# Batched multi-head graph attention with layer norm, adjacency bias and residual

A Trainium2 kernel in raw Bass, and a series of changes to it. Each change is traced through the code, then its result is given.

The kernel works through 32 batches as a software pipeline: each `Slot` finishes the batch before, runs attention for the current one and projects the next, in 16 steps that every engine walks through in its own order. PE does the transposes, projections, scores and value products. Activation takes the high halves and exponentials, Vector the logits, statistics and low halves, Pool the layer norm and splits, and SP the loads, stores, stacking copies and transposes. Most buffers have two halves chosen by batch or chunk parity, and the PSUM banks are reused from step to step. All ordering between engines comes from semaphores whose wait values are mostly computed from the batch number, head and chunk.

## The inputs

The reference program's inputs, by name, type and shape:

~~~text
x: float32 [32, 256, 512]
adj: float32 [32, 256, 256]
L0_gnn_Wq: float32 [512, 512]
L0_gnn_Wk: float32 [512, 512]
L0_gnn_Wv: float32 [512, 512]
L0_gnn_Wo: float32 [512, 512]
~~~

## The kernel

This version passes the check below. Parts that the changes do not touch are left out, as marked.

~~~python
import concourse.bass as bass
from concourse import mybir
from contextlib import ExitStack
F32 = mybir.dt.float32
F16 = mybir.dt.float16
I32 = mybir.dt.int32
ACT = mybir.ActivationFunctionType
ALU = mybir.AluOpType
AX = mybir.AxisListType
NB, N, D, H = 32, 256, 512, 16
HD = D // H
P = 128
NU = N // P
NC = D // P
HC = P // HD
NK = 3
EPS = 1e-5
H_UP = 10
W_UP = 14
DOWN = 2.0 ** -19
UP = H_UP + W_UP - 19
K_UP = 16.0 * D ** -0.5
K_SUM_DOWN = 1.0 / N
XJ = (0, 2)
YJ = tuple(j for j in range(HC) if j not in XJ)
NX, NY = len(XJ), len(YJ)
S_OF = (0, 1, 2) * 5 + (1,)
JOBS = ("q01", "q23", "k01", "k23", "o0", "o1", "v0", "v1")
NJ = len(JOBS)
class Slot:
    def __init__(self, i, off, prev, cur, nxt):
        self.i, self.off = i, off
        self.prev, self.cur, self.nxt = prev, cur, nxt
        self.first = i == 0 and off == -1 if isinstance(i, int) else False
    def batch(self, d):
        return 2 * self.i + (self.off + d)
    def par(self, d):
        return (self.off + d) % 2
    def half(self, d):
        return self.i + (self.off + d) // 2
    def has(self, d):
        return {-1: self.prev, 0: self.cur, 1: self.nxt}[d]
    def uses(self, j):
        return self.prev if j in (4, 5) else self.nxt
def emit(nc, x_d, adj_d, wq_d, wk_d, wv_d, wo_d, out_d):
# ... lines 46 to 49 left out
    with ctx:
        def sb(name, shape, dt=F32):
            return ctx.enter_context(nc.sbuf_tensor(name, shape, dt))
        def sem(name):
            return ctx.enter_context(nc.semaphore(name))
# ... lines 55 to 89 left out
        k_diag = sb("k_diag", [P, NC, HC], F16)
        q_stack = sb("q_stack", [NK * HD, 2, HC, NC, N], F16)
        k_stack = sb("k_stack", [NK * HD, 2, HC, NC, N], F16)
        v_sb = sb("v_sb", [P, 2, NU, D])
        logits = sb("logits", [P, 4, NU, N])
# ... lines 95 to 97 left out
        some_qk = sb("some_qk", [P, 2, NU, H])
        some = sb("some", [P, NU, HC])
        recip = sb("recip", [P, NU, HC])
        norm = sb("norm", [P, 2, NU, P])
        norm_t = sb("norm_t", [P, N])
        o_norm = sb("o_norm", [P, 2, N])
        probs_t = sb("probs_t", [P, 2, NY, NU, N])
        p16 = sb("p16", [P, NX, 2, NU * N], F16)
        pt16 = sb("pt16", [P, 2, NX, 4 * NU, P], F16)
        v16 = sb("v16", [P, 2, 2, NX, NU, NC, HD], F16)
        o_hi = sb("o_hi", [P, 2, NC, N], F16)
        o_lo = sb("o_lo", [P, 2, NC, N], F16)
        ps = ctx.enter_context(nc.psum_tensor("ps", [P, 8, 512], F32))
        S_BANK, PT_BANK, PV_BANK, PJ_BANK, AUX_BANK = 0, 3, 4, 5, 7
        W_BANKS, TOP_COL = 4, P
        def max_bank(w):
            return PV_BANK if w < 3 else AUX_BANK
        w_in = [sem(f"w_in{w}") for w in range(4)]
        x_in = [sem(f"x_in{i}") for i in range(2)]
        adj_in = [sem(f"adj_in{i}") for i in range(2)]
        xres_in = [sem(f"xres_in{i}") for i in range(2)]
        out_done = [sem(f"out_done{i}") for i in range(2)]
        q_stacked = sem("q_stacked")
        k_stacked = [sem(f"k_stacked{j}") for j in range(HC)]
        consts_set = sem("consts_set")
        ident_set = sem("ident_set")
        consts_dve = sem("consts_dve")
# ... lines 125 to 157 left out
        rows_tested = sem("rows_tested")
        norm_step = sem("norm_step")
        norm_ready = sem("norm_ready")
        norm_turned = sem("norm_turned")
        norm_taken = sem("norm_taken")
        o_ready = sem("o_ready")
        o_hi_ready = sem("o_hi_ready")
        o_split = sem("o_split")
        def need(eng, s, value):
            if isinstance(value, int) and value <= 0:
                return
            eng.wait_ge(s, value)
        def by_dma(h):
            return NX * (h // HC) + XJ.index(h % HC)
        def by_pe(h):
            return NY * (h // HC) + YJ.index(h % HC)
        def turned_before(t, d, h):
            if h % HC in XJ:
                return p_split, NC * NX * t.batch(d) + by_dma(h) - NX + 1
            return pt_full, NC * NY * t.batch(d) + by_pe(h) - NY + 1
        def bank_user_before(h):
            heads = [g for g in range(h - H, h) if S_OF[g % H] == S_OF[h]]
            return heads[-1]
        def pj_full_at(t, j):
            return NJ * t.batch(1) + (j + 1)
        def pj_taken_at(t, j):
            return (NJ // 2) * t.batch(1) + (j // 2 + 1)
        def full_step(t, j):
            if t.nxt:
                return 3 if j == 3 and not t.prev else 1
            return {4: 5, 5: 3}[j]
        def taken_step(t, j):
            if t.nxt:
                return 2 if j in (2, 3) and not t.prev else 1
            return 4
        def bank_free_at(t, j):
            return pj_taken_at(t, j) - (1 if t.nxt else 3)
        def aux_at(t, k):
            return 3 * t.batch(1) + (k + 3)
        def head(t, s):
            d = s // H
            return (d, s % H) if t.has(d) else (None, None)
        def turn_h_steps(t):
            return (9, 12) if t.first else (7, 10) if t is second else (6, 9)
        def round_h_steps(t):
            return (9, 12) if t.first else (8, 11) if t is second else (7, 10)
        def take_h_steps(t):
            return (9, 12) if t.first or t is second else (8, 12)
        def residual_steps(t):
            return (10, 12) if t is last else (11, 13)
        WO_STEP = 7
        first = Slot(0, -1, False, False, True)
        second = Slot(0, 0, False, True, True)
        def pair(i):
            a = Slot(i, 1, True, True, True)
            return a, Slot(i, 2, True, True, True)
        last = Slot(0, NB - 1, True, True, False)
        tail = Slot(0, NB, True, False, False)
        LOOPS = (NB - 2) // 2
        def run(eng, slot):
            slot(first)
            slot(second)
            for i in range(LOOPS):
                for t in pair(i):
                    slot(t)
            slot(last)
            slot(tail)
        block = ctx.enter_context(nc.Block())
        @block.sync
        def _(sp):
            def load_w(w, w_d):
                sp.dma_start(w_nat[:, w], w_d.rearrange("(o p) k -> p o k", p=P)).then_inc(w_in[w], 16)
            sp.dma_start(xs[:, 0], xv[0]).then_inc(x_in[0], 16)
            load_w(0, wq_d)
            load_w(1, wk_d)
            load_w(2, wv_d)
            sp.dma_start(xs[:, 1], xv[1]).then_inc(x_in[1], 16)
            sp.dma_start(adj_raw[:, 0], av[0]).then_inc(adj_in[0], 16)
            load_w(3, wo_d)
            for i in range(2):
                sp.sem_inc(out_done[i], 16 * NU)
            def stack(t, dst, blk, part, j, signal):
                sp.dma_start(dst[HD * blk:HD * blk + HD, t.par(1), j],
                             part[HD * j:HD * j + HD]).then_inc(signal, 16)
            def turn(t, h):
                if not t.cur or h < 0 or h % HC not in XJ:
                    return
                c, k = h // HC, XJ.index(h % HC)
                sp.wait_ge(p_split, NC * NX * t.batch(0) + by_dma(h) + 1)
                need(sp, pv_done, NC * t.batch(0) + (c - 1))
                sp.dma_start_transpose(pt16[:, c % 2, k], p16[:, k].rearrange("p l n -> p (l n)"))\
                  .then_inc(pt16_in[c % 2][k], 16)
            def slot(t):
                for s in range(H):
                    turn(t, s - 1)
                    if s == 0 and t.nxt:
                        sp.wait_ge(xn_ready, NU * t.batch(2))
                        sp.dma_start(xs[:, t.par(3)], xv[wrap(t, 3)]).then_inc(x_in[t.par(3)], 16)
                        need(sp, adj_scaled, t.batch(1))
                        need(sp, adj_checked, t.batch(1))
                        sp.dma_start(adj_raw[:, t.par(2)], av[wrap(t, 2)]).then_inc(adj_in[t.par(2)], 16)
                    if s == 0 and t.cur:
                        sp.wait_ge(out_done[t.par(0)], 16 * NU * t.half(0) + 16 * NU)
                        sp.dma_start(x_res[:, t.par(0)], xv[t.batch(0)]).then_inc(xres_in[t.par(0)], 16)
                    if s in (5, 6) and t.nxt:
                        if s == 5:
                            need(sp, scores_ready, H * t.batch(0))
                        sp.wait_ge(pj_hi, 4 * t.batch(1) + 2)
                        for j in range(HC):
                            stack(t, q_stack, s - 5, q_hi, j, q_stacked)
                    if s == 7 and t.nxt:
                        for g in range(2):
                            sp.wait_ge(pj_taken[g], pj_taken_at(t, g))
                        for j in range(HC):
                            stack(t, q_stack, 2, q_lo, j, q_stacked)
                    if s in (9, 11) and t.nxt:
                        sp.wait_ge(pj_hi, 4 * t.batch(1) + 4)
                        for j in (s - 9, s - 8):
                            for blk in (0, 2):
                                stack(t, k_stack, blk, k_hi, j, k_stacked[j])
                    if s in (10, 12) and t.nxt:
                        for g in range(2):
                            sp.wait_ge(pj_taken[g], pj_taken_at(t, 2 + g))
                        for j in (s - 10, s - 9):
                            stack(t, k_stack, 1, k_lo, j, k_stacked[j])
                    if s in (14, 15) and t.prev:
                        u = s - 14
                        sp.wait_ge(pj_taken[u], pj_taken_at(t, 4 + u))
                        sp.dma_start(ov[t.batch(-1)][:, u, :], x_res[:, t.par(-1), u, :])\
                          .then_inc(out_done[t.par(-1)], 16)
            def wrap(t, d):
                b = t.batch(d)
                return b % NB
            run(sp, slot)
            for i in range(2):
                sp.wait_ge(out_done[i], 16 * NU * (NB // 2 + 1))
                sp.wait_ge(x_in[i], 16 * (NB // 2 + 1))
                sp.wait_ge(adj_in[i], 16 * (NB // 2 + (i == 0)))
        @block.gpsimd
        def _(pool):
            g = nc.gpsimd
            g.memset(ident[:], 0.0).then_inc(consts_set, 1)
            g.memset(minus_half[:], -0.5).then_inc(consts_set, 1)
            pool.wait_ge(consts_set, 2)
            g.affine_select(out=ident[:], in_=ident[:], compare_op=ALU.not_equal, fill=1.0, base=0,
                            pattern=[[-1, P]], channel_multiplier=1).then_inc(ident_set, 1)
            pool.wait_ge(ident_set, 1)
            g.memset(ones_row[:], 1.0).then_inc(ones_set, 1)
            def layernorm(t, d):
                pool.wait_ge(ln_stats, NU * (t.batch(d) + 1))
                g.tensor_tensor(rstd[:], var_s[:], minus_half[:], ALU.pow).then_inc(rstd_ready, 1)
                pool.wait_ge(rstd_ready, t.batch(d) + 1)
                if d == 2:
                    pool.wait_ge(aux_full, aux_at(t, 1) - 3 if not t.first else 2)
                for u in range(NU):
                    g.tensor_scalar(xn[:, u, :], xs[:, t.par(d), u, :], neg_mean[:, u:u + 1],
                                    rstd[:, u:u + 1], ALU.add, ALU.mult).then_inc(xn_ready, 1)
            layernorm(first, 1)
            def scale_adj(t):
                pool.wait_ge(adj_in[t.par(1)], 16 * t.half(1) + 16)
                need(pool, logits_ready, NU * H * t.batch(0))
                g.tensor_scalar(adj_s[:, t.par(1)], adj_raw[:, t.par(1)], adj_scale[:, 0:1], 1.0,
                                ALU.mult, ALU.mult).then_inc(adj_scaled, 1)
            def split_probs(t, s):
                d, h = head(t, s)
                if d is None or h % HC not in XJ:
                    return
                k = XJ.index(h % HC)
                pool.wait_ge(p_hi, NC * NX * t.batch(d) + by_dma(h) + 1)
                g.tensor_tensor(p16[:, k, 1], probs[:, h % 4].rearrange("p u n -> p (u n)"), p16[:, k, 0],
                                ALU.subtract).then_inc(p_split, 1)
            def spread_norm(t, c):
                pool.wait_ge(norm_step, 2 * (NC * t.batch(0) + c) + 2)
                need(pool, norm_turned, NC * t.batch(0) + (c - 1))
                wide = [P, NU, HC, HD]
                g.tensor_tensor(norm[:, c % 2].rearrange("p u (j d) -> p u j d", j=HC),
                                recip[:].unsqueeze(3).broadcast_to(wide), some[:].unsqueeze(3).broadcast_to(wide),
                                ALU.mult).then_inc(norm_ready, 1)
            def take_o(t, d, c):
                pool.wait_ge(o_hi_ready, NC * t.batch(d) + (c + 1))
                g.tensor_tensor(o_lo[:, t.par(d), c, :], o_norm[:, c % 2], o_hi[:, t.par(d), c, :],
                                ALU.subtract).then_inc(o_split, 1)
            def split_v(t):
                for u in range(NU):
                    pool.wait_ge(pj_taken[u], (NJ // 2) * (t.batch(0) + 1))
                need(pool, pv_done, NC * (t.batch(0) - 1) + 1)
                for k, j in enumerate(XJ):
                    v_of = v_sb[:, t.par(0)].rearrange("p u (c j d) -> p u c j d", c=NC, j=HC)[:, :, :, j, :]
                    n = 2 * NX * t.batch(0) + 2 * k
                    g.tensor_scalar(v16[:, t.par(0), 0, k], v_of, 1.0, 1.0, ALU.mult, ALU.mult).then_inc(v16_ready, 1)
                    pool.wait_ge(v16_ready, n + 1)
                    g.tensor_tensor(v16[:, t.par(0), 1, k], v_of, v16[:, t.par(0), 0, k], ALU.subtract)\
                     .then_inc(v16_ready, 1)
            def slot(t):
                if t.first:
                    pool.wait_ge(scales_ready, 2)
                for s in range(H):
                    if s == 0 and t.nxt:
                        scale_adj(t)
                    if s % 4 == 3 and t.cur:
                        spread_norm(t, s // 4)
                    split_probs(t, s)
                    if s == 1 and t.cur:
                        split_v(t)
                    if s == 2 and t.nxt:
                        layernorm(t, 2)
                    if s in (2, 6) and t.prev:
                        take_o(t, -1, NC - 2 + s // 4)
                    if s in (10, 14) and t.cur:
                        take_o(t, 0, s // 4 - 2)
                    if s == 10 and t.nxt:
                        pool.wait_ge(pj_hi, 4 * t.batch(1) + 4)
                        g.tensor_tensor(k_diag[:], k_sum[:].unsqueeze(2).broadcast_to([P, NC, HC]),
                                        head_mask[:].unsqueeze(1).broadcast_to([P, NC, HC]), ALU.mult)\
                         .then_inc(k_diag_ready, 1)
            run(pool, slot)
        @block.scalar
        def _(act):
            a = nc.scalar
            def take_weights(w):
                act.wait_ge(scales_ready, w + 1)
                for kc in range(NC):
                    take_weight(w, kc, kc % W_BANKS)
            def take_weight(w, kc, bank):
                act.wait_ge(wt_ready, NC * w + kc + 1)
                a.activation(w_hi[:, w, kc, :], ps[:, bank, :], ACT.Copy, scale=w_scale[:, w:w + 1])\
                 .then_inc(wt_hi_taken, 1)
            def take_h(t, d, k, full):
                act.wait_ge(aux_full, full)
                a.activation(ht_hi[:, t.par(d), 2 * k:2 * k + 2, :],
                             ps[:, AUX_BANK, :].rearrange("p (c n) -> p c n", c=2), ACT.Relu)\
                 .then_inc(aux_hi, 1)
            take_h(first, 1, 0, 1)
            take_weights(0)
            take_h(first, 1, 1, 2)
            take_weights(1)
            def exp_rows(t, s):
                d, h = head(t, s)
                if d is None:
                    return
                need(act, *turned_before(t, d, h))
                for u in range(NU):
                    act.wait_ge(logits_ready, NU * H * t.batch(d) + (NU * h + u + 1))
# ... lines 401 to 422 left out
            def take_norm(t, d, c):
                act.wait_ge(norm_turned, NC * t.batch(d) + (c + 1))
                need(act, o_ready, NC * t.batch(d) + c)
                a.activation(norm_t[:], ps[:, PV_BANK, N:2 * N], ACT.Copy).then_inc(norm_taken, 1)
            def take_o(t, d, c):
                act.wait_ge(o_ready, NC * t.batch(d) + (c + 1))
                if c == 0:
                    act.wait_ge(pj_full, NJ * t.batch(d) + 6)
                a.activation(o_hi[:, t.par(d), c, :], o_norm[:, c % 2], ACT.Copy).then_inc(o_hi_ready, 1)
# ... lines 432 to 448 left out
            def take_v(t, d, u):
                act.wait_ge(pj_full, NJ * t.batch(d) + (7 + u))
                if u == 0:
                    need(act, pv_done, NC * t.batch(d - 1))
                a.activation(v_sb[:, t.par(d), u, :], ps[:, PJ_BANK + u, :], ACT.Copy, scale=DOWN)\
                 .then_inc(pj_taken[u], 1)
            def slot(t):
                for s in range(H):
                    if s == 1 and t.prev:
                        take_norm(t, -1, NC - 1)
                    if s % 4 == 1 and s >= 5 and t.cur:
                        take_norm(t, 0, s // 4 - 1)
                    if t.nxt:
                        if s in (2, 4):
                            take_q(t, s // 2 - 1)
                        if s in (6, 8):
                            take_k(t, s // 2 - 3)
                    if s in (1, 5) and t.prev:
                        take_o(t, -1, NC - 2 + s // 4)
                    if s in (9, 13) and t.cur:
                        take_o(t, 0, s // 4 - 2)
                    if s == 0 and t.cur:
                        take_v(t, 0, 1)
                    if t.nxt:
                        if s in round_h_steps(t):
                            k = round_h_steps(t).index(s)
                            take_h(t, 2, k, aux_at(t, k))
                        if s == 14:
                            take_v(t, 1, 0)
                    if t.first and s == 8:
                        take_weights(2)
                    if t is second and s - 1 in range(WO_STEP, WO_STEP + NC):
                        kc = s - 1 - WO_STEP
                        take_weight(3, kc, PJ_BANK + kc % 2)
                    exp_rows(t, s + 2)
                    round_probs(t, s + 1)
                    take_probs_t(t, s - 1)
            run(act, slot)
        @block.vector
        def _(dve):
# ... lines 489 to 493 left out
            for j in range(HC):
                v.memset(head_mask[HD * j:HD * j + HD, j:j + 1], K_SUM_DOWN).then_inc(consts_dve, 1)
            dve.wait_ge(consts_dve, 3 + HC)
            def ln_statistics(t, d, u):
                if u == 0:
                    dve.wait_ge(x_in[t.par(d)], 16 * t.half(d) + 16)
                v.bn_stats(stats[:, u, :], xs[:, t.par(d), u, :]).then_inc(stat_step, 1)
            def ln_mean_var(t, d):
                step = 2 * NU * t.batch(d)
                for u in range(NU):
                    dve.wait_ge(stat_step, step + (u + 1))
                    v.bn_aggr(mean_var[:, u, :], stats[:, u, :]).then_inc(stat_step, 1)
                dve.wait_ge(stat_step, step + 2 * NU)
                v.tensor_scalar(neg_mean[:], mean_var[:, :, 0], -1.0, None, ALU.mult).then_inc(ln_stats, 1)
                v.tensor_scalar(var_s[:], mean_var[:, :, 1], EPS, 2.0 ** (-2 * H_UP), ALU.add, ALU.mult)\
                 .then_inc(ln_stats, 1)
            def weight_max(w):
                dve.wait_ge(w_in[w], 16)
                v.tensor_reduce(out=w_max[:, w:w + 1], in_=w_nat[:, w].rearrange("p o k -> p (o k)"),
                                axis=AX.X, op=ALU.max, apply_absolute_value=True).then_inc(w_max_found, 1)
            def weight_row_max(w):
                dve.wait_ge(w_row_turned, w + 1)
                v.reduce_max(w_row_max[0:1, w:w + 1], ps[0:1, max_bank(w), 0:P], AX.X).then_inc(w_row_max_found, 1)
            def weight_scale(w):
                one, step = slice(w, w + 1), 3 * w
                dve.wait_ge(w_top_found, w + 1)
                v.tensor_scalar(w_top[:, one], ps[:, max_bank(w), TOP_COL + w:TOP_COL + w + 1],
                                2.0 ** (-20 if w < 2 else -60), None, ALU.max).then_inc(scale_step, 1)
                dve.wait_ge(scale_step, step + 1)
                v.tensor_scalar(w_pow[:, one].bitcast(I32), w_top[:, one].bitcast(I32), 0x7F800000, None,
# ... lines 524 to 527 left out
                if w == 1:
                    v.tensor_scalar(sigma[:], w_pow[:, 0:1], w_pow[:, 1:2], 2.0 ** -(2 * UP + 4),
                                    ALU.mult, ALU.mult)
                    v.tensor_scalar(adj_scale[:], w_inv[:, 0:1], w_inv[:, 1:2], -2.0 * 2.0 ** (2 * UP + 4),
                                    ALU.mult, ALU.mult)
                if w == 3:
                    v.tensor_scalar(out_scale[:], w_pow[:, 2:3], w_pow[:, 3:4], 2.0 ** -(UP + W_UP),
                                    ALU.mult, ALU.mult)
                v.tensor_tensor(w_scale[:, one], w_inv[:, one], w_up[:, one], ALU.mult)\
                 .then_inc(scales_ready, 1)
            def weight_rest(w):
                dve.wait_ge(scales_ready, w + 1)
                for kc in range(NC):
                    weight_chunk_rest(w, kc, kc % W_BANKS)
            def weight_chunk_rest(w, kc, bank):
                dve.wait_ge(wt_hi_taken, NC * w + kc + 1)
                v.scalar_tensor_tensor(out=w_lo[:, w, kc, :], in0=ps[:, bank, :],
                                       scalar=w_scale[:, w:w + 1], in1=w_hi[:, w, kc, :],
                                       op0=ALU.mult, op1=ALU.subtract).then_inc(wt_taken, 1)
            def take_h(t, d, k, n_hi):
                dve.wait_ge(aux_hi, n_hi)
                two = ps[:, AUX_BANK, :].rearrange("p (c n) -> p c n", c=2)
                v.scalar_tensor_tensor(out=ht_lo[:, t.par(d), 2 * k:2 * k + 2, :], in0=two, scalar=0.0,
                                       in1=ht_hi[:, t.par(d), 2 * k:2 * k + 2, :],
                                       op0=ALU.max, op1=ALU.subtract).then_inc(aux_taken, 1)
            for u in range(NU):
                ln_statistics(first, 1, u)
            ln_mean_var(first, 1)
            weight_max(0)
            weight_row_max(0)
            weight_scale(0)
            take_h(first, 1, 0, 1)
            weight_max(1)
            weight_row_max(1)
            weight_rest(0)
            take_h(first, 1, 1, 2)
            weight_scale(1)
            weight_rest(1)
            def logit_rows(t, s):
                d, h = head(t, s)
                if d is None:
                    return
                dve.wait_ge(scores_ready, H * t.batch(d) + (h + 1))
                if h == 0:
                    dve.wait_ge(adj_scaled, t.batch(d) + 1)
                need(dve, probs_ready, H * t.batch(d) + (h - 3))
                for u in range(NU):
                    v.tensor_tensor_reduce(out=logits[:, h % 4, u, :], in0=ps[:, S_BANK + S_OF[h], N * u:N * u + N],
                                           in1=adj_s[:, t.par(d), u, :], scale=sigma[:, 0:1], scalar=3e38,
                                           op0=ALU.add, op1=ALU.min,
                                           accum_out=row_min[:, t.par(d), u, h:h + 1]).then_inc(logits_ready, 1)
            def invert(t, d, c):
                if c == 0:
                    dve.wait_ge(rows_tested, 2 * (t.batch(d) + 1))
                dve.wait_ge(probs_ready, H * t.batch(d) + HC * (c + 1))
                need(dve, norm_ready, NC * t.batch(d) + c)
                hs = slice(HC * c, HC * c + HC)
                v.reciprocal(recip[:], row_sum[:, t.par(d), :, hs]).then_inc(norm_step, 1)
                v.scalar_tensor_tensor(out=some[:], in0=row_min[:, t.par(d), :, hs], scalar=0.0,
                                       in1=some_qk[:, t.par(d), :, hs], op0=ALU.not_equal, op1=ALU.max)\
                 .then_inc(norm_step, 1)
            def take_o(t, d, c):
                dve.wait_ge(norm_taken, NC * t.batch(d) + (c + 1))
                dve.wait_ge(pv_done, NC * t.batch(d) + (c + 1))
                need(dve, o_split, NC * t.batch(d) + (c - 1))
                v.tensor_tensor(o_norm[:, c % 2], ps[:, PV_BANK, 0:N], norm_t[:], ALU.mult).then_inc(o_ready, 1)
            def take_qk(t, j):
                dve.wait_ge(pj_hi, 4 * t.batch(1) + (j + 1))
                g = j % 2
                hi, lo = (q_hi, q_lo) if j < 2 else (k_hi, k_lo)
                v.scalar_tensor_tensor(out=lo[:, 2 * g:2 * g + 2, :].rearrange("p c n -> p (c n)"),
                                       in0=ps[:, PJ_BANK + g, :], scalar=-DOWN if j < 2 else DOWN,
                                       in1=hi[:, 2 * g:2 * g + 2, :].rearrange("p c n -> p (c n)"),
                                       op0=ALU.mult, op1=ALU.subtract).then_inc(pj_taken[g], taken_step(t, j))
            def check_adj(t):
                dve.wait_ge(adj_in[t.par(1)], 16 * t.half(1) + 16)
                v.tensor_reduce(out=adj_max[:, t.par(1), :], in_=adj_raw[:, t.par(1)], axis=AX.X, op=ALU.max,
                                apply_absolute_value=True).then_inc(adj_checked, 1)
            def test_rows(t):
                dve.wait_ge(aux_full, aux_at(t, 2))
                dve.wait_ge(adj_checked, t.batch(1) + 1)
                v.scalar_tensor_tensor(out=some_qk[:, t.par(1)],
                                       in0=ps[:, AUX_BANK, 0:NU * H].rearrange("p (u h) -> p u h", u=NU),
                                       scalar=0.0,
                                       in1=adj_max[:, t.par(1), :].unsqueeze(2).broadcast_to([P, NU, H]),
                                       op0=ALU.not_equal, op1=ALU.max).then_inc(rows_tested, 1)
                dve.wait_ge(rows_tested, 2 * t.batch(1) + 1)
                dve.sem_inc(aux_taken, 1)
                v.tensor_scalar(some_qk[:, t.par(1)], some_qk[:, t.par(1)], 0.0, None, ALU.not_equal)\
                 .then_inc(rows_tested, 1)
            def residual(t, u):
                dve.wait_ge(pj_full, pj_full_at(t, 4 + u))
                dve.wait_ge(xres_in[t.par(-1)], 16 * t.half(-1) + 16)
                v.scalar_tensor_tensor(out=x_res[:, t.par(-1), u, :], in0=ps[:, PJ_BANK + u, :],
                                       scalar=out_scale[:, 0:1], in1=x_res[:, t.par(-1), u, :],
                                       op0=ALU.mult, op1=ALU.add).then_inc(pj_taken[u], taken_step(t, 4 + u))
            def slot(t):
                for s in range(H):
                    logit_rows(t, s + 3)
                    if s % 4 == 2 and t.cur:
                        invert(t, 0, s // 4)
                    if s == 3 and t.prev:
                        take_o(t, -1, NC - 1)
                    if s % 4 == 3 and s >= 4 and t.cur:
                        take_o(t, 0, s // 4 - 1)
                    if t.nxt:
                        if s == (5 if t.first else 0):
                            ln_statistics(t, 2, 0)
                        if s == (5 if t.first else 1):
                            ln_statistics(t, 2, 1)
                            ln_mean_var(t, 2)
                        if s in (3, 5, 7, 9):
                            take_qk(t, (s - 3) // 2)
                        if s == (10 if t.first else 4):
                            check_adj(t)
                        if s in take_h_steps(t):
                            k = take_h_steps(t).index(s)
                            take_h(t, 2, k, 2 * t.batch(2) + (k + 1))
                        if s == 14:
                            test_rows(t)
                    if t.prev and s in residual_steps(t):
                        residual(t, residual_steps(t).index(s))
                    if t.first:
                        if s == 3:
                            weight_max(2)
                        if s == 6:
                            weight_row_max(2)
                        if s == 7:
                            weight_scale(2)
                        if s == 8:
                            weight_rest(2)
                    if t is second:
                        if s == 2:
                            weight_max(3)
                        if s == 5:
                            weight_row_max(3)
                        if s == 6:
                            weight_scale(3)
                        if s - 1 in range(WO_STEP, WO_STEP + NC):
                            kc = s - 1 - WO_STEP
                            weight_chunk_rest(3, kc, PJ_BANK + kc % 2)
            run(dve, slot)
        @block.tensor
        def _(pe):
# ... lines 672 to 689 left out
            def turn_max(w):
                pe.wait_ge(w_max_found, w + 1)
                need(pe, scale_step, 3 * w)
                if w == 3:
                    pe.wait_ge(aux_taken, aux_at(first, 2))
                tr(ps[0:1, max_bank(w), 0:P], w_max[:, w:w + 1], ident[:]).then_inc(w_row_turned, 1)
            def spread_max(w):
                pe.wait_ge(ones_set, 1)
                pe.wait_ge(w_row_max_found, w + 1)
                mm(ps[:, max_bank(w), TOP_COL + w:TOP_COL + w + 1], ones_row[:], w_row_max[0:1, w:w + 1],
                   start=True, stop=True).then_inc(w_top_found, 1)
            def turn_last_weights(kc):
                if kc < 2:
                    pe.wait_ge(pj_taken[kc], bank_free_at(second, 4 + kc))
                else:
                    pe.wait_ge(wt_taken, NC * 3 + kc - 1)
                for o in range(NC):
                    m = tr(ps[:, PJ_BANK + kc % 2, P * o:P * o + P], w_nat[:, 3, o, P * kc:P * kc + P], ident[:])
                m.then_inc(wt_ready, 1)
# ... lines 709 to 717 left out
            THREE = ((0, 0), (0, 1), (1, 0))
            W = (w_hi, w_lo)
            HT = (ht_hi, ht_lo)
            O = (o_hi, o_lo)
# ... lines 722 to 743 left out
            def project_last(t, d, c):
                pe.wait_ge(o_split, NC * t.batch(d) + (c + 1))
                for u in range(NU):
                    if c == 0:
                        pe.wait_ge(pj_taken[u], bank_free_at(tail, 4 + u))
                    for k, (a, b) in enumerate(THREE):
                        m = mm(ps[:, PJ_BANK + u, :], O[a][:, t.par(d), c, P * u:P * u + P], W[b][:, 3, c, :],
                               start=(c == 0 and k == 0), stop=(c == NC - 1 and k == len(THREE) - 1))
                    if c == NC - 1:
                        m.then_inc(pj_full, full_step(tail, 4 + u))
            def project(t, s):
                j, part = s // 2, s % 2
                if not t.uses(j) or t is tail:
                    return
                if part == 0:
                    need(pe, pj_taken[j % 2], bank_free_at(t, j))
                    if j == 0:
                        pe.wait_ge(aux_taken, 2 if t.first else aux_at(t, 1) - 3)
                    if j == 4:
                        pe.wait_ge(o_split, NC * t.batch(0))
                    if t.first and j in (0, 2, 6):
                        pe.wait_ge(wt_taken, NC * (1 + {0: 0, 2: 1, 6: 2}[j]))
                    if t is second and j in (6, 7):
                        pe.wait_ge(wt_taken, NC * 3 + NC - 7 + j)
                products = part_products(t, j)
                half = len(products) // 2
                for o, l, r, start, stop in products[half * part:half * part + half]:
                    m = mm(o, l, r, start=start, stop=stop)
                if part == 1:
                    m.then_inc(pj_full, full_step(t, j))
            def scores(t, s):
                d, h = head(t, s)
                if d is None:
                    return
                c, j = h // HC, h % HC
                if h == 0:
                    pe.wait_ge(q_stacked, 16 * NK * HC * (t.batch(d) + 1))
                if h < HC:
                    pe.wait_ge(k_stacked[j], 16 * NK * (t.batch(d) + 1))
                need(pe, logits_ready, NU * (H * t.batch(d) + bank_user_before(h) + 1))
                for u in range(NU):
                    m = mm(ps[:, S_BANK + S_OF[h], N * u:N * u + N], q_stack[:, t.par(d), j, c, P * u:P * u + P],
                           k_stack[:, t.par(d), j, c, :], start=True, stop=True)
                m.then_inc(scores_ready, 1)
            def turn_probs(t, s):
                d, h = head(t, s)
                if d is None or h % HC not in YJ:
                    return
                pe.wait_ge(probs_ready, H * t.batch(d) + (h + 1))
                n = by_pe(h)
                need(pe, pt_taken, NC * NY * t.batch(d) + n)
                for mh in range(NU):
                    for u in range(NU):
                        m = tr(ps[:, PT_BANK, N * mh + P * u:N * mh + P * u + P],
                               probs[:, h % 4, u, P * mh:P * mh + P], ident[:])
                m.then_inc(pt_full, 1)
            def turn_norm(t, d, c):
                pe.wait_ge(norm_ready, NC * t.batch(d) + (c + 1))
                need(pe, o_ready, NC * t.batch(d) + c)
                if t is second and c == 0:
                    pe.wait_ge(scale_step, 3 * 2 + 1)
                for u in range(NU):
                    m = tr(ps[:, PV_BANK, N + P * u:N + P * u + P],
                           norm[:, c % 2, u, :], ident[:])
                m.then_inc(norm_turned, 1)
            def values(t, d, c):
                for k in range(NX):
                    pe.wait_ge(pt16_in[c % 2][k], 16 * (2 * t.batch(d) + (c // 2 + 1)))
                pe.wait_ge(pt_taken, NC * NY * t.batch(d) + NY * (c + 1))
                pe.wait_ge(norm_taken, NC * t.batch(d) + (c + 1))
                if c == 0:
                    for u in range(NU):
                        pe.wait_ge(pj_taken[u], (NJ // 2) * (t.batch(d) + 1))
                    pe.wait_ge(v16_ready, 2 * NX * (t.batch(d) + 1))
                for mh in range(NU):
                    for j in range(HC):
                        o = ps[HD * j:HD * j + HD, PV_BANK, 0:N]
                        if j in YJ:
                            h = HC * c + j
                            m = mm(o, v_sb[:, t.par(d), mh, HD * h:HD * h + HD],
                                   probs_t[:, c % 2, YJ.index(j), mh, :], start=(mh == 0), stop=(mh == NU - 1))
                            continue
                        k = XJ.index(j)
                        for i, (a, b) in enumerate(THREE):
                            m = mm(o, v16[:, t.par(d), a, k, mh, c, :],
                                   pt16[:, c % 2, k, 2 * NU * b + mh:2 * NU * b + mh + NU + 1:NU, :],
                                   start=(mh == 0 and i == 0), stop=(mh == NU - 1 and i == len(THREE) - 1))
                m.then_inc(pv_done, 1)
# ... lines 832 to 839 left out
            def slot(t):
                for s in range(H):
                    if t.first:
                        if s == 7:
                            turn_max(2)
                        if s == 8:
                            spread_max(2)
                            turn_weights(2)
                    if t is second:
                        if s == 4:
                            turn_max(3)
                        if s == 6:
                            spread_max(3)
                        if s == 7:
                            pe.wait_ge(scale_step, 3 * 3 + 1)
                    if t.first and s == H - 2:
                        pe.wait_ge(wt_taken, 3 * NC)
                    if not t.first:
                        scores(t, s + 4)
                    elif s == H - 2:
                        scores(t, H)
                        scores(t, H + 1)
                    elif s == H - 1:
                        scores(t, H + 2)
                        scores(t, H + 3)
                    project(t, s)
                    turn_probs(t, s)
                    if t.nxt:
                        if s in turn_h_steps(t):
                            k = turn_h_steps(t).index(s)
                            turn_h(t, 2, k, aux_at(t, k))
                        if s == 13:
                            row_test(t)
                    if s == 0 and t.prev:
                        turn_norm(t, -1, NC - 1)
                    if t.cur and s >= 4 and s % 4 == 0:
                        turn_norm(t, 0, s // 4 - 1)
                    if s == 2 and t.prev:
                        values(t, -1, NC - 1)
                    if t.cur and s >= 4 and s % 4 == 2:
                        values(t, 0, s // 4 - 1)
                    if t is second and s in range(WO_STEP, WO_STEP + NC):
                        turn_last_weights(s - WO_STEP)
                    if t is last and s in (13, 15):
                        project_last(t, 0, s // 15)
                    if t is tail and s in (3, 4):
                        project_last(t, -1, NC - 5 + s)
            run(pe, slot)
_INS = ["x", "adj", "L0_gnn_Wq", "L0_gnn_Wk", "L0_gnn_Wv", "L0_gnn_Wo"]
def kernel(**inputs):
    import numpy as _np
    import concourse.bacc as _bacc
    from concourse import mybir as _mybir
    from concourse.bass_utils import run_bass_kernel_spmd as _run
    nc = _bacc.Bacc("TRN2", target_bir_lowering=False, num_devices=1)
    arrays, args = {}, []
    for name in _INS:
        a = _np.ascontiguousarray(inputs[name])
        arrays[f"in_{name}"] = a
        args.append(nc.dram_tensor(f"in_{name}", a.shape, _mybir.dt.from_np(a.dtype), kind="ExternalInput").ap())
    out = nc.dram_tensor("out_0", inputs["x"].shape, _mybir.dt.float32, kind="ExternalOutput").ap()
# ... lines 901 to 903 left out
~~~

## The check

Each version is built for the chip and then run in the instruction-level simulator with its race detector on. The run must end, and the outputs must be finite and agree with the reference within bounds. A version can fail by a data race (a PSUM bank conflict among them), a semaphore race, a deadlock, NaN or inf, wrong values, a read of memory that it has not written, or a refusal by the build. The simulator fills memory that was never written with NaN and refuses most reads of bytes that still belong to an earlier tile.

## Change 1, to the kernel above

This one passes the check and is taken as given; a later change starts from it.

~~~diff
--- before.py
+++ after.py
@@ -112,6 +112,7 @@
         W_BANKS, TOP_COL = 4, P
         def max_bank(w):
             return PV_BANK if w < 3 else AUX_BANK
+        waits_met = sem("waits_met")
         w_in = [sem(f"w_in{w}") for w in range(4)]
         x_in = [sem(f"x_in{i}") for i in range(2)]
         adj_in = [sem(f"adj_in{i}") for i in range(2)]
@@ -167,6 +168,8 @@
             if isinstance(value, int) and value <= 0:
                 return
             eng.wait_ge(s, value)
+        def settle(eng):
+            eng.sem_inc(waits_met, 1)
         def by_dma(h):
             return NX * (h // HC) + XJ.index(h % HC)
         def by_pe(h):
@@ -217,7 +220,7 @@
         def run(eng, slot):
             slot(first)
             slot(second)
-            for i in range(LOOPS):
+            with eng.Fori(0, LOOPS) as i:
                 for t in pair(i):
                     slot(t)
             slot(last)
@@ -316,6 +319,7 @@
             def scale_adj(t):
                 pool.wait_ge(adj_in[t.par(1)], 16 * t.half(1) + 16)
                 need(pool, logits_ready, NU * H * t.batch(0))
+                settle(pool)
                 g.tensor_scalar(adj_s[:, t.par(1)], adj_raw[:, t.par(1)], adj_scale[:, 0:1], 1.0,
                                 ALU.mult, ALU.mult).then_inc(adj_scaled, 1)
             def split_probs(t, s):
@@ -324,28 +328,25 @@
                     return
                 k = XJ.index(h % HC)
                 pool.wait_ge(p_hi, NC * NX * t.batch(d) + by_dma(h) + 1)
+                settle(pool)
                 g.tensor_tensor(p16[:, k, 1], probs[:, h % 4].rearrange("p u n -> p (u n)"), p16[:, k, 0],
                                 ALU.subtract).then_inc(p_split, 1)
-            def spread_norm(t, c):
-                pool.wait_ge(norm_step, 2 * (NC * t.batch(0) + c) + 2)
-                need(pool, norm_turned, NC * t.batch(0) + (c - 1))
-                wide = [P, NU, HC, HD]
-                g.tensor_tensor(norm[:, c % 2].rearrange("p u (j d) -> p u j d", j=HC),
-                                recip[:].unsqueeze(3).broadcast_to(wide), some[:].unsqueeze(3).broadcast_to(wide),
-                                ALU.mult).then_inc(norm_ready, 1)
             def take_o(t, d, c):
                 pool.wait_ge(o_hi_ready, NC * t.batch(d) + (c + 1))
+                settle(pool)
                 g.tensor_tensor(o_lo[:, t.par(d), c, :], o_norm[:, c % 2], o_hi[:, t.par(d), c, :],
                                 ALU.subtract).then_inc(o_split, 1)
             def split_v(t):
                 for u in range(NU):
                     pool.wait_ge(pj_taken[u], (NJ // 2) * (t.batch(0) + 1))
                 need(pool, pv_done, NC * (t.batch(0) - 1) + 1)
+                settle(pool)
                 for k, j in enumerate(XJ):
                     v_of = v_sb[:, t.par(0)].rearrange("p u (c j d) -> p u c j d", c=NC, j=HC)[:, :, :, j, :]
                     n = 2 * NX * t.batch(0) + 2 * k
                     g.tensor_scalar(v16[:, t.par(0), 0, k], v_of, 1.0, 1.0, ALU.mult, ALU.mult).then_inc(v16_ready, 1)
                     pool.wait_ge(v16_ready, n + 1)
+                    settle(pool)
                     g.tensor_tensor(v16[:, t.par(0), 1, k], v_of, v16[:, t.par(0), 0, k], ALU.subtract)\
                      .then_inc(v16_ready, 1)
             def slot(t):
@@ -354,8 +355,6 @@
                 for s in range(H):
                     if s == 0 and t.nxt:
                         scale_adj(t)
-                    if s % 4 == 3 and t.cur:
-                        spread_norm(t, s // 4)
                     split_probs(t, s)
                     if s == 1 and t.cur:
                         split_v(t)
@@ -502,6 +501,7 @@
                 step = 2 * NU * t.batch(d)
                 for u in range(NU):
                     dve.wait_ge(stat_step, step + (u + 1))
+                    settle(dve)
                     v.bn_aggr(mean_var[:, u, :], stats[:, u, :]).then_inc(stat_step, 1)
                 dve.wait_ge(stat_step, step + 2 * NU)
                 v.tensor_scalar(neg_mean[:], mean_var[:, :, 0], -1.0, None, ALU.mult).then_inc(ln_stats, 1)
@@ -571,6 +571,7 @@
                 if h == 0:
                     dve.wait_ge(adj_scaled, t.batch(d) + 1)
                 need(dve, probs_ready, H * t.batch(d) + (h - 3))
+                settle(dve)
                 for u in range(NU):
                     v.tensor_tensor_reduce(out=logits[:, h % 4, u, :], in0=ps[:, S_BANK + S_OF[h], N * u:N * u + N],
                                            in1=adj_s[:, t.par(d), u, :], scale=sigma[:, 0:1], scalar=3e38,
@@ -580,16 +581,24 @@
                 if c == 0:
                     dve.wait_ge(rows_tested, 2 * (t.batch(d) + 1))
                 dve.wait_ge(probs_ready, H * t.batch(d) + HC * (c + 1))
-                need(dve, norm_ready, NC * t.batch(d) + c)
-                hs = slice(HC * c, HC * c + HC)
+                need(dve, norm_turned, NC * t.batch(d) + (c - 1))
+                settle(dve)
+                hs, n = slice(HC * c, HC * c + HC), NC * t.batch(d) + c
                 v.reciprocal(recip[:], row_sum[:, t.par(d), :, hs]).then_inc(norm_step, 1)
                 v.scalar_tensor_tensor(out=some[:], in0=row_min[:, t.par(d), :, hs], scalar=0.0,
                                        in1=some_qk[:, t.par(d), :, hs], op0=ALU.not_equal, op1=ALU.max)\
                  .then_inc(norm_step, 1)
+                dve.wait_ge(norm_step, 2 * n + 2)
+                settle(dve)
+                wide = [P, NU, HC, HD]
+                v.tensor_tensor(norm[:, c % 2].rearrange("p u (j d) -> p u j d", j=HC),
+                                recip[:].unsqueeze(3).broadcast_to(wide), some[:].unsqueeze(3).broadcast_to(wide),
+                                ALU.mult).then_inc(norm_ready, 1)
             def take_o(t, d, c):
                 dve.wait_ge(norm_taken, NC * t.batch(d) + (c + 1))
                 dve.wait_ge(pv_done, NC * t.batch(d) + (c + 1))
                 need(dve, o_split, NC * t.batch(d) + (c - 1))
+                settle(dve)
                 v.tensor_tensor(o_norm[:, c % 2], ps[:, PV_BANK, 0:N], norm_t[:], ALU.mult).then_inc(o_ready, 1)
             def take_qk(t, j):
                 dve.wait_ge(pj_hi, 4 * t.batch(1) + (j + 1))
~~~

## Change 2, on top of change 1

This one passes the check and is taken as given; later changes start from it.

~~~diff
--- before.py
+++ after.py
@@ -247,7 +247,9 @@
                     return
                 c, k = h // HC, XJ.index(h % HC)
                 sp.wait_ge(p_split, NC * NX * t.batch(0) + by_dma(h) + 1)
+                settle(sp)
                 need(sp, pv_done, NC * t.batch(0) + (c - 1))
+                settle(sp)
                 sp.dma_start_transpose(pt16[:, c % 2, k], p16[:, k].rearrange("p l n -> p (l n)"))\
                   .then_inc(pt16_in[c % 2][k], 16)
             def slot(t):
@@ -312,6 +314,7 @@
                 pool.wait_ge(rstd_ready, t.batch(d) + 1)
                 if d == 2:
                     pool.wait_ge(aux_full, aux_at(t, 1) - 3 if not t.first else 2)
+                settle(pool)
                 for u in range(NU):
                     g.tensor_scalar(xn[:, u, :], xs[:, t.par(d), u, :], neg_mean[:, u:u + 1],
                                     rstd[:, u:u + 1], ALU.add, ALU.mult).then_inc(xn_ready, 1)
@@ -319,7 +322,6 @@
             def scale_adj(t):
                 pool.wait_ge(adj_in[t.par(1)], 16 * t.half(1) + 16)
                 need(pool, logits_ready, NU * H * t.batch(0))
-                settle(pool)
                 g.tensor_scalar(adj_s[:, t.par(1)], adj_raw[:, t.par(1)], adj_scale[:, 0:1], 1.0,
                                 ALU.mult, ALU.mult).then_inc(adj_scaled, 1)
             def split_probs(t, s):
~~~

## Change 3, on top of change 2

~~~diff
--- before.py
+++ after.py
@@ -322,6 +322,7 @@
             def scale_adj(t):
                 pool.wait_ge(adj_in[t.par(1)], 16 * t.half(1) + 16)
                 need(pool, logits_ready, NU * H * t.batch(0))
+                settle(pool)
                 g.tensor_scalar(adj_s[:, t.par(1)], adj_raw[:, t.par(1)], adj_scale[:, 0:1], 1.0,
                                 ALU.mult, ALU.mult).then_inc(adj_scaled, 1)
             def split_probs(t, s):
@@ -891,7 +892,7 @@
                         values(t, 0, s // 4 - 1)
                     if t is second and s in range(WO_STEP, WO_STEP + NC):
                         turn_last_weights(s - WO_STEP)
-                    if t is last and s in (13, 15):
+                    if t is last and s in (11, 15):
                         project_last(t, 0, s // 15)
                     if t is tail and s in (3, 4):
                         project_last(t, -1, NC - 5 + s)
~~~

The change restores `settle(pool)` in `scale_adj` and issues the first `project_last` of slot `last` at step 11 instead of 13. Two things are to be checked: whether the `pj_taken` waits of `project_last` can be met by `residual` at Vector steps 10 and 12 without needing later PE work, and whether `o_split` reaches its count without later PE work.

`project_last` waits for `pj_taken[u]` at `bank_free_at(tail, 4 + u)` = 4 * 33 + 3 - 3 = 132. The 32 slots with a next batch, with `take_v` at step 0 of `last` for `pj_taken[1]`, bring each count to 128, and `residual` in `last` adds 4. It needs `pj_full` at 261 and 262; `project` gives 261 when job 4 ends at PE step 9 and 264 when job 5 ends at step 11, and in step 11 `project` stands before `project_last`. Vector must reach step 12 for the second `residual`. Its `logit_rows` there takes head 15, whose `scores` open PE step 11, and `take_o` at step 11 takes `pv_done` from `values` at PE step 10. All of that PE work is issued earlier.

`o_split` must reach 4 * 31 + 1 = 125. Pool's `take_o` for chunk 0 is at step 10, Activation's at 9 and Vector's at 7. They rest on `values` at PE step 6 and `turn_norm` at steps 4 and 8. Pool's preceding `split_probs` takes head 10, which Vector's `logit_rows` handles at step 7. PE can block at step 11 and be released.

Verdict: it passes the check.

Result: the version passed the check.

## Change 4, on top of change 2

~~~diff
--- before.py
+++ after.py
@@ -201,13 +201,13 @@
             d = s // H
             return (d, s % H) if t.has(d) else (None, None)
         def turn_h_steps(t):
-            return (9, 12) if t.first else (7, 10) if t is second else (6, 9)
+            return (9, 12) if t.first else (6, 9)
         def round_h_steps(t):
-            return (9, 12) if t.first else (8, 11) if t is second else (7, 10)
+            return (9, 12) if t.first else (7, 10)
         def take_h_steps(t):
-            return (9, 12) if t.first or t is second else (8, 12)
+            return (9, 12) if t.first else (8, 12)
         def residual_steps(t):
-            return (10, 12) if t is last else (11, 13)
+            return (6, 8) if t is last else (11, 13)
         WO_STEP = 7
         first = Slot(0, -1, False, False, True)
         second = Slot(0, 0, False, True, True)
@@ -322,6 +322,7 @@
             def scale_adj(t):
                 pool.wait_ge(adj_in[t.par(1)], 16 * t.half(1) + 16)
                 need(pool, logits_ready, NU * H * t.batch(0))
+                settle(pool)
                 g.tensor_scalar(adj_s[:, t.par(1)], adj_raw[:, t.par(1)], adj_scale[:, 0:1], 1.0,
                                 ALU.mult, ALU.mult).then_inc(adj_scaled, 1)
             def split_probs(t, s):
@@ -873,7 +874,10 @@
                     elif s == H - 1:
                         scores(t, H + 2)
                         scores(t, H + 3)
-                    project(t, s)
+                    if t is not last:
+                        project(t, s)
+                    elif s in (4, 5, 6, 7):
+                        project(t, s + 4)
                     turn_probs(t, s)
                     if t.nxt:
                         if s in turn_h_steps(t):
@@ -891,7 +895,7 @@
                         values(t, 0, s // 4 - 1)
                     if t is second and s in range(WO_STEP, WO_STEP + NC):
                         turn_last_weights(s - WO_STEP)
-                    if t is last and s in (13, 15):
+                    if t is last and s in (11, 15):
                         project_last(t, 0, s // 15)
                     if t is tail and s in (3, 4):
                         project_last(t, -1, NC - 5 + s)
~~~

The change gives slot `second` the common `turn_h`, `round_h` and `take_h` steps, moves `project`, `residual` and `project_last` earlier in slot `last`, and restores `settle(pool)`. Two things are to be checked: whether `project`'s `o_split` wait at step 4 can be met before that step's `turn_norm`, and whether `weight_scale(3)` reads `AUX_BANK` before `turn_h` in `second` overwrites it.

In `last`, step 4 now calls `project(t, 8)`, job 4, which waits for `o_split` at 4 * 31 = 124. That count needs Pool's `take_o` of chunk 3, hence `o_hi_ready` 124 from Activation's step 5. There `take_norm(t, 0, 0)` comes first and waits for `norm_turned` 125, given by PE's `turn_norm` at step 4, after `project`. The circle PE, Pool, Activation, PE is closed.

That fault lies in batch 31; an earlier one is met in `second`, batch 0. `max_bank(3)` is `AUX_BANK`. At PE step 6 `spread_max(3)` writes it and raises `w_top_found` to 4, releasing the `ps[:, max_bank(w), ...]` read in Vector's `weight_scale(3)`. Later in that step PE issues `turn_h`, filling the bank that `take_h` reads. PE's wait for `scale_step` 10, which follows the read, stands at step 7; `turn_max(3)` asked only for 9.

Write and read are thus unordered in one bank. The Trainium skill's page "PSUM — Partial Sum Buffer" says two engines in one bank and quadrant at the same time collide whatever their bytes.

Verdict: it fails with a data race.

Result: the version failed with a data race.

~~~text
PsumBankConflict: PSUM bank conflict (core 0): DVE READ(ps) and the earlier PE WRITE(ps) both use PSUM bank 7, partitions 0-31, and nothing orders them: the earlier instruction is PE instruction #324 and engine DVE is only synchronized with PE instructions through #306. Two engines may not access one 2048-byte PSUM bank within the same 32-partition quadrant at the same time, reads included and whether or not their bytes overlap (here partitions 0-127 on PE and 0-127 on DVE): the bank is one single-ported RAM per partition and the hardware does not arbitrate. On trn2 the NEFF runs to completion and NRT reports TRAINIUM_NC_ERROR_TYPE_PSUM_COLLISION (NRT_EXEC_COMPLETED_WITH_ERR, code 1004), a colliding read can return corrupted data and a colliding Activation or DVE write is mostly dropped; measured for every pairing of a PE write, an Activation read or write and a DVE read or write in one block, clean across quadrants and across banks. Order the two with a semaphore wait, or put them on different banks. (neuron-cc's scheduler fences such pairs, in a pass concourse does not run; Tile serializes the accesses to each PSUM bank.)
[cut]
~~~

## Change 5, on top of change 2

~~~diff
--- before.py
+++ after.py
@@ -322,6 +322,7 @@
             def scale_adj(t):
                 pool.wait_ge(adj_in[t.par(1)], 16 * t.half(1) + 16)
                 need(pool, logits_ready, NU * H * t.batch(0))
+                settle(pool)
                 g.tensor_scalar(adj_s[:, t.par(1)], adj_raw[:, t.par(1)], adj_scale[:, 0:1], 1.0,
                                 ALU.mult, ALU.mult).then_inc(adj_scaled, 1)
             def split_probs(t, s):
@@ -357,6 +358,12 @@
                 for s in range(H):
                     if s == 0 and t.nxt:
                         scale_adj(t)
+                    if s == 2 and t.cur:
+                        split_v(t)
+                    if s in (0, 4) and t.prev:
+                        take_o(t, -1, NC - 2 + s // 4)
+                    if s % 4 == 0 and s >= 8 and t.cur:
+                        take_o(t, 0, s // 4 - 2)
                     split_probs(t, s)
                     if s == 1 and t.cur:
                         split_v(t)
~~~

The change restores `settle(pool)` in `scale_adj` and adds calls of `split_v` and `take_o` to Pool's slot, at steps 2 and 0, 4, 8, 12, beside the existing calls. Two things are to be checked: whether `o_split` and `v16_ready` advance per batch by exactly what their waiters count, and whether each added call's wait can be met at its place in Pool's order.

`split_v` puts four increments on `v16_ready`, and its own wait counts from `n = 2 * NX * t.batch(0) + 2 * k`. In `second` the batch is 0, so the call at step 1 takes the count from 0 to 4, with waits for 1 and 3. The added call at step 2 starts again with n = 0. It rewrites `v16[:, t.par(0), 0, 0]`, then `pool.wait_ge(v16_ready, n + 1)` asks for 1, already exceeded. The subtract reads that high half with nothing holding it behind the write. By the Trainium skill's "GPSIMD Engine Reference", completion gates only what waits on the instruction's semaphore.

These rewritten bits are unchanged, so this read alone would not harm a chip. The doubled `o_split` would: job 4 in batch 1's slot waits for 4, which chunks 0 and 1 of batch 0 alone supply. That wait comes after step 2.

The added `split_v` repeats `pj_taken` waits that step 1 passed, so it does not stall. `second` has no previous batch, so the first added `take_o` is at step 8, after the unordered read.

Verdict: it fails with a data race.

Result: the version failed with a data race.

~~~text
RaceCondition: Single-core race (core 0)
READ(v16) without proper synchronization with prior op WRITE(v16) which is Pool instruction #24, but this READ is only synchronized with Pool instructions through #22.
Prior Instruction I-595 :  PL TensorScalarPtr out=[dt.float16@v16_set:[[2048, 128], [1, 256]]] in=[dt.float32@v_sb_set:[[2048, 128], [128, 8], [1, 32]], 1, 1] op0=AluOpType.mult reverse0=False op1=AluOpType.mult reverse1=False apply_transpose=False is_tensor_scalar_addr=False is_scalar_tensor_tensor=False is_tensor_tensor_scan=False negate_second_output=False  update:S[v16_ready]++1
Current Instruction I-598 :  PL TensorTensor out=[dt.float16@v16_set+512:[[2048, 128], [1, 256]]] in=[dt.float32@v_sb_set:[[2048, 128], [128, 8], [1, 32]], dt.float16@v16_set:[[2048, 128], [1, 256]]] op=AluOpType.subtract  update:S[v16_ready]++1
~~~
